# A change to a kernel

A Trainium2 kernel in raw Bass. Each change is traced through the code before it is run; then its result is given, and at the end why.

## The inputs

From the reference program:

~~~python
kernel_name = 'mk_prb_d2_jaxref_r8_7fa0b8'
~~~

The reference program's inputs, by name, type and shape:

~~~text
L0_attn_x: float32 [8, 512, 128]
L0_attn_Wk: float32 [128, 128]
L0_attn_Wq: float32 [128, 128]
L0_attn_Wv: float32 [128, 128]
L0_attn_Wo: float32 [128, 128]
L0_attn_bo: float32 [128]
L0_attn_kln_w: float32 [8]
L0_attn_kln_b: float32 [8]
L0_attn_qln_w: float32 [8]
L0_attn_qln_b: float32 [8]
L0_ffn_norm_gamma: float32 [128]
L0_ffn_slot_norm_gamma: float32 [128]
L0_ffn_slot_embeds: float32 [8, 64, 128]
L0_ffn_w1: float32 [8, 128, 512]
L0_ffn_b1: float32 [8, 512]
L0_ffn_w2: float32 [8, 512, 128]
L0_ffn_b2: float32 [8, 128]
L1_attn_w_q12: float32 [128, 256]
L1_attn_w_k12: float32 [128, 256]
L1_attn_w_v: float32 [128, 128]
L1_attn_lambda_q1: float32 [128]
L1_attn_lambda_k1: float32 [128]
L1_attn_lambda_q2: float32 [128]
L1_attn_lambda_k2: float32 [128]
L1_ffn_ln1_weight: float32 [128]
L1_ffn_ln1_bias: float32 [128]
L1_ffn_ln2_weight: float32 [128]
L1_ffn_ln2_bias: float32 [128]
L1_ffn_qkv_weight: float32 [256, 128]
L1_ffn_proj_weight: float32 [128, 128]
L1_ffn_router_weight: float32 [128, 8]
L1_ffn_moe_w1: float32 [8, 128, 512]
L1_ffn_moe_w2: float32 [8, 512, 128]
~~~

## The kernel

This version passes the check below. Parts that the changes do not touch are left out, as marked.

~~~python
from contextlib import ExitStack
import concourse.bass as bass
from concourse import mybir
ALU = mybir.AluOpType
ACT = mybir.ActivationFunctionType
F32 = mybir.dt.float32
F32R = mybir.dt.float32r
BF16 = mybir.dt.bfloat16
I32 = mybir.dt.int32
X = mybir.AxisListType.X
P = 128
B, T, D = 8, 512, 128
NT = T // P
TILES = B * NT
H, HD = 16, 8
ES, EXP, SLOTS = 512, 8, 64
HID = 512
NJ = HID // P
EPS = 1e-5
NEG = -1.0e30
# ... lines 21 to 27 stand in the diff
class Chain:
    def __init__(self, eng, sem):
        self.eng, self.sem, self.start, self.n, self.it, self.per = eng, sem, 0, 0, 0, 0
    def loop(self, it, per):
        self.start, self.n, self.it, self.per = self.start + self.n, 0, it, per
    def end_loop(self, times):
        assert self.n == self.per, (self.n, self.per)
        self.start, self.n, self.it, self.per = self.start + times * self.per, 0, 0, 0
    def link(self, ins):
        self.n += 1
        ins.then_inc(self.sem, 1)
        self.eng.wait_ge(self.sem, self.it * self.per + (self.start + self.n))
def at(half, par, per, n):
    return half * (2 * per) + (par * per + n)
G = 4
NG = H // G
SL = 32
# ... lines 45 to 72 left out
    def __init__(self, rounds, eng, sem, stream, times=1):
        self.eng, self.sem, self.names, self.times = eng, sem, rounds.streams[stream], times
# ... lines 75 to 93 left out
        for kt in range(NT):
# ... lines 95 to 156 left out
        for c, (turn, hidden, output) in enumerate(((-2.5, 0, 2), (-1.5, 1, 4), (-0.8, 3, 5))):
# ... lines 158 to 164 left out
def build(nc, x_in, wqkv_in, wo_in, bo_in, qlnw_in, qlnb_in, klnw_in, klnb_in, gam_in, sgam_in, slots_in,
          w1_in, b1_in, w2_in, b2_in, wq12_in, wk12_in, wv_in, lams_in,
          lnc_in, wqkv1_in, wproj_in, wr_in, mw1_in, mw2_in, out):
    ctx = ExitStack()
    with ctx:
        def sb(name, shape, dt=F32, at=None):
            return (at or ctx).enter_context(nc.sbuf_tensor(name, shape, dt))
        def sem(name):
            return ctx.enter_context(nc.semaphore(name))
        pair01 = [ctx.enter_context(nc.psum_tensor(f"banks{i}", [P, 2, 512], F32)) for i in range(4)]
        bank = [pair01[i // 2][:, i % 2, :] for i in range(8)]
        banks2 = [pair01[i][:] for i in range(3)]
        x = sb("x", [P, TILES + 2 * NT, D])
        ident = sb("ident", [P, P])
        st = sb("st", [P, TILES + 2 * NT, 2])
        sd = sb("sd", [P, TILES])
        rstd = sb("rstd", [P, TILES])
        bn6 = sb("bn6", [P, 8, 6])
        mv = sb("mv", [P, NT, 2])
        wo = sb("wo", [P, D])
        bo = sb("bo", [P, D])
        eps = sb("eps", [P, 1])
        turns = sem("turns")
        s_x = [sem(f"x_in{c}") for c in range(4)]
        s_w = sem("weights_in")
        s_const = sem("constants_made")
        dve_own, act_own, pool_own = sem("dve_own"), sem("act_own"), sem("pool_own")
        s_var = sem("variance_ready")
        s_sd = sem("deviation_ready")
        s_out = sem("out_written")
        memQ = ctx.enter_context(ExitStack())
        qkv = sb("qkv", [P, TILES, 3 * D], at=memQ)
# ... lines 197 to 241 stand in the diff
        xc = C("xc", [P, NT, D])
        gam, sgam = C("gam", [P, D]), C("sgam", [P, D])
        se, sn = C("se", [P, 4, D]), C("sn", [P, 4, D])
        sns = C("sns", [P, 4, 3])
        snT = C("snT", [P, ES])
        xf = C("xf", [P, TILES + 2 * NT])
        xfa = C("xfa", [P, 3, TILES])
# ... lines 249 to 256 left out
        b1, b2 = C("b1", [P, EXP * NJ]), C("b2", [P, EXP])
        hT = C("hT", [P, NJ, 512])
        pair = C("pair", [P, B, P])
# ... lines 260 to 262 left out
        C_in = sem("C_weights_in")
        C_ss, C_sd, C_snp, C_sns = sem("C_sn_sq"), sem("C_sn_sd"), sem("C_snT_psum"), sem("C_snT_sbuf")
        C_sn = sem("C_sn_ready")
        C_xf = sem("C_xf_sd")
# ... lines 267 to 272 left out
        C_hp, C_hs = sem("C_hidden_psum"), sem("C_hidden_sbuf")
        C_ep, C_es = sem("C_expert_psum"), sem("C_expert_sbuf")
        C_pp, C_ps = sem("C_pair_psum"), sem("C_pair_sbuf")
# ... lines 276 to 281 stand in the diff
        Dm = lambda name, shape, dt=F32, at=memD: sb("D_" + name, shape, dt, at=at)
        y = Dm("y", [P, TILES + 2 * NT, D])
        ao = Dm("ao", [P, TILES, D])
# ... lines 285 to 288 left out
        memD1 = ctx.enter_context(ExitStack())
        D1 = lambda name, shape, dt=F32: Dm(name, shape, dt, memD1)
# ... lines 291 to 370 left out
        memF.close()
        memD.close()
        rows_dram = nc.dram_tensor("rows_dram", (EXP * CAP, RW), F32, kind="Internal").ap()
        y_dram = nc.dram_tensor("y_dram", (2 * B * T, D), F32, kind="Internal").ap()
        block = ctx.enter_context(nc.Block())
        @block.sync
        def _(sp):
# ... lines 378 to 391 stand in the diff
                    "(j p) d -> p j d", p=P)).then_inc(C_w[par], 16)
            expert_weights(0, 0)
            expert_weights(0, 1)
            with sp.Fori(0, B // 2) as hb:
                for par in range(2):
                    sp.wait_ge(C_ta, C_ROUNDS.passed("ta", hb, False, "u", par, 3))
                    sp.dma_start(comb_dram[bass.ds(hb * 2 + par, 1)].squeeze(0),
# ... lines 399 to 406 left out
            with sp.Fori(0, B // 2) as hb:
                for par in range(2):
                    sp.wait_ge(C_op, at(hb, par, NT, NT))
                    sp.dma_start(cst[:, par, :, :].rearrange("p m n -> p (m n)"),
                                 comb_dram[bass.ds(hb * 2 + par, 1)].squeeze(0)).then_inc(C_st[par], 16)
            sp.wait_ge(B_const, 1)
            def spread_keys(it, first):
                skips = [Skip(B_ROUNDS, sp, B_kp[g], f"K{g}", 64) for g in range(NG)] if first else None
                for item in B_ROUNDS.streams["misc"]:
# ... lines 416 to 418 left out
                    sp.wait_ge(B_me, B_ROUNDS.passed("misc", it, item in EARLY, kind, g, 0))
                    for r in range(G):
                        rows = slice(SL * r, SL * r + SL)
                        sp.dma_start(kp[rows, g % NG, r, :].bitcast(F32), kt_[rows, g % 2, :].bitcast(F32)
                                     ).then_inc(B_kp[g % NG], 16)
# ... lines 424 to 428 left out
            for g in range(NG):
                sp.wait_ge(B_kp[g], 64 * 2 * (B // 2 + 2))
            sp.sem_inc(B_end, 1)
            sp.wait_ge(B_end, 5)
# ... lines 433 to 437 left out
            for n in range(4):
                sp.dma_start(lam[:, n, :], lams_in[n, :].partition_broadcast(P)).then_inc(D_in, 16)
# ... lines 440 to 485 left out
        def _(pool):
            g = nc.gpsimd
            own = Chain(pool, pool_own)
            g.memset(eps[:], EPS).then_inc(s_const, 1)
# ... lines 490 to 496 stand in the diff
            own.link(g.memset(mask_q[:], 0.0))
            own.link(g.memset(mask_k[:], 1.0))
            own.link(g.affine_select(out=mask_q[:], in_=mask_q[:], compare_op=ALU.is_ge, fill=NEG, base=0,
                                     pattern=[[-1, P]], channel_multiplier=1))
            own.link(g.affine_select(out=mask_k[:], in_=mask_k[:], compare_op=ALU.is_ge, fill=0.0, base=0,
                                     pattern=[[1, P]], channel_multiplier=-1))
            g.memset(qs[:].bitcast(F32), 0.0)
            own.link(g.memset(ks[:].bitcast(F32), 0.0))
            own.link(g.memset(vp[:], 0.0))
            g.memset(ks[:].bitcast(F32).rearrange("p a t (h s) -> p (a t h) s", s=SL)[:, :, 3 * HD:3 * HD + 2], 1.0)
            own.link(g.memset(vp[:].rearrange("p a t (h s) -> p (a t h) s", s=SL)[:, :, HD:HD + 1], 1.0))
            g.memset(kp[:].bitcast(F32), 0.0).then_inc(B_const, 1)
            pool.wait_ge(B_in, 16 * 4)
# ... lines 510 to 515 left out
            pool.wait_ge(B_const, 1)
            with pool.Fori(0, B // 2) as hb:
                own.loop(hb, 2 * 8)
                for par in range(2):
                    i0 = hb * (2 * NT) + par * NT
                    g_last = NG * par + NG - 1 - PG
                    for n, padded, ready in ((1, ks, B_ks), (0, qs, B_qs)):
                        pool.wait_ge(B_mf, B_ROUNDS.passed("misc", hb, False, "KZ"[1 - n], g_last, 0))
# ... lines 524 to 540 left out
                        g.tensor_tensor(low, flat, dst[:, :, 0:HD].bitcast(F32), ALU.subtract).then_inc(ready, 1)
                        pool.wait_ge(ready, hb * 2 + (par + 1))
                    pool.wait_ge(B_pv, B_ROUNDS.passed("pv", hb, False, "pv", g_last, NT - 1))
# ... lines 544 to 548 left out
                    ins.then_inc(B_v, 1)
                    xb = x[:, bass.ds(i0, NT), :]
                    pool.wait_ge(C_os, TILES + 4)
                    g.tensor_tensor(xb, xb, bo[:].unsqueeze(1).broadcast_to([P, NT, D]), ALU.add).then_inc(B_bo, 1)
# ... lines 553 to 570 left out
            with pool.Fori(0, NT) as j:
                for par in range(2):
# ... lines 573 to 586 left out
                    g.tensor_tensor(sc[:].rearrange("p n t h -> p n t h"), sc[:],
                                    smx[:].unsqueeze(2).broadcast_to([P, 4, S1, H]), ALU.subtract).then_inc(D_sub, 1)
# ... lines 589 to 604 left out
            own.link(g.affine_select(out=tri[:], in_=tri[:], compare_op=ALU.is_gt, fill=0.0, base=0,
                                     pattern=[[1, P]], channel_multiplier=-1))
# ... lines 607 to 610 left out
            for k in range(2):
                g.iota(ids[:, k, :], pattern=[[P, TILES]], base=k * B * T, channel_multiplier=1).then_inc(F_const, 1)
# ... lines 613 to 642 left out
                                in_=yo[:, par, m, :], in_offset=None, bounds_check=2 * B * T - 1, oob_is_err=False
                            ).then_inc(G_zs[par], 16)
        @block.vector
# ... lines 646 to 708 stand in the diff
                for item in C_ROUNDS.order:
                    kind, b, u = item
                    ahead = item in C_ROUNDS.early
# ... lines 712 to 715 left out
                    if kind == "g":
                        wait(C_sp, "s", "s", b - 2, 0)
                        i0 = (it + ahead) * (2 * NT) + b * NT
                        for t in range(NT):
                            ins = v.tensor_scalar(xc[:, t, :], x[:, bass.ds(i0 + t, 1), :].squeeze(1),
                                                  st[:, bass.ds(i0 + t, 1), 0], xf[:, bass.ds(i0 + t, 1)],
# ... lines 722 to 734 left out
                    elif kind == "u" and u >= 4:
                        wait(C_tp, "turn", "u", b, u)
                        if u == 4:
                            wait(C_sp, "s", "s", b - 1, 0)
                        v.tensor_copy(disp[:, :, (u - 4) * P:(u - 3) * P],
                                      bank[C_TURN_BANKS[C_ROUNDS.streams["turn"].index(item) % 3]][:].rearrange(
                                          "p (t n) -> p t n", t=NT)).then_inc(C_td, 1)
                    if first and kind in skips and not (kind == "u" and u < 4):
                        skips[kind].after(item)
            dve_round_c(-1, True)
            with dve.Fori(0, B // 2) as it:
# ... lines 746 to 754 stand in the diff
                    dve.wait_ge(C_ep, at(pr, par, 1, 1) + 1)
                    if par == 0:
                        dve.wait_ge(C_pp, pr * 2 + 2)
                    v.tensor_scalar(pair[:, :, par * SLOTS:(par + 1) * SLOTS],
                                    bank[4 + par][:].rearrange("p (b s) -> p b s", b=B),
                                    b2[:, bass.ds(pr * 2 + par, 1)], None, ALU.add).then_inc(C_es, 1)
            dve.wait_ge(C_crs, 1)
            with dve.Fori(0, B // 2) as hb:
                for par in range(2):
                    for t in range(NT):
                        i = hb * (2 * NT) + (par * NT + t)
                        xi = x[:, bass.ds(i, 1), :].squeeze(1)
                        dve.wait_ge(C_op, at(hb, par, NT, t + 1) + 2 * NT)
                        v.scalar_tensor_tensor(out=xi, in0=bank[t][:, 0:D], scalar=crs[:, bass.ds(i, 1)], in1=xi,
                                               op0=ALU.mult, op1=ALU.add).then_inc(C_os, 1)
            def dve_round(it, first):
                skips = {"q": Skip(B_ROUNDS, dve, B_mx, "q"), "m": Skip(B_ROUNDS, dve, B_md, "m"), "rows": Skip(B_ROUNDS, dve, B_m, "rows")} if first else None
                def max_q(item):
                    _, g, i = item
                    qt, hp = divmod(i, 2)
                    dve.wait_ge(B_s1, B_ROUNDS.passed("q", it, item in EARLY, "q", g, i))
                    v.tensor_reduce(mneg[:, g % 2, qt, 2 * hp:2 * hp + 2], banks2[pair_of_banks(item)][:, :, 0:(qt + 1) * P],
                                    X, ALU.max, negate=True).then_inc(B_mx, 1)
                def max_rows(item):
                    _, g, i = item
                    dve.wait_ge(B_mx, B_ROUNDS.passed("q", it, item in EARLY, "q", g, i))
                    rows = qs[:, g // NG, :, :].rearrange("p t (h s) -> p t h s", s=SL)[:, :, G * (g % NG):G * (g % NG) + G, :]
                    own.link(v.tensor_copy(rows[:, :, :, 3 * HD], mneg[:, g % 2, :, :]))
                    v.tensor_tensor(rows[:, :, :, 3 * HD + 1], mneg[:, g % 2, :, :],
                                    rows[:, :, :, 3 * HD].bitcast(F32), ALU.subtract).then_inc(B_m, 1)
                def masked(item):
                    _, g, kt = item
                    dve.wait_ge(B_ex, B_ROUNDS.passed("k", it, item in EARLY, "k", g, 2 * kt + 1))
                    w = pt[:, :, PT_AT[kt]:PT_AT[kt] + P]
                    v.scalar_tensor_tensor(out=w, in0=w, scalar=BIG, in1=mask_k[:].unsqueeze(1).broadcast_to([P, G, P]),
                                           op0=ALU.min, op1=ALU.mult).then_inc(B_md, 1)
                def normalise(g):
                    dve.wait_ge(B_mf, B_ROUNDS.passed("misc", it, False, "O", g, 0))
                    o = bank[6][:].rearrange("p (t h s) -> p t h s", t=NT, h=G)
                    own.link(v.reciprocal(orc[:], o[:, :, :, HD]))
                    if g % NG == 0:
                        dve.wait_ge(B_mf, B_ROUNDS.passed("misc", it, False, "A", g - 1, 0))
# ... lines 797 to 800 left out
                    dve.sem_inc(B_me, 1)
                def residual(g):
                    dve.wait_ge(B_mf, B_ROUNDS.passed("misc", it, False, "W", g, 0))
                    dve.wait_ge(B_bo, at(it, g // NG, 1, 1))
                    xb = x[:, bass.ds(it * (2 * NT) + (g // NG) * NT, NT), :].rearrange("p t d -> p (t d)")
                    own.link(v.tensor_tensor(xb, bank[6][:], xb, ALU.add))
                    dve.sem_inc(B_me, 1)
# ... lines 808 to 866 left out
            for n in range(2):
                ins = v.tensor_tensor_reduce(out=lam[:, 2 * n, :], in0=lam[:, 2 * n, :], in1=lam[:, 2 * n + 1, :],
                                             scale=1.0, scalar=0.0, op0=ALU.mult, op1=ALU.add,
                                             accum_out=lms[:, n:n + 1])
# ... lines 871 to 1038 left out
            def dve_round_g(it, first):
                skips = {"t": Skip(G_ROUNDS, dve, G_ts, "t"), "y": Skip(G_ROUNDS, dve, G_ys, "y")} if first else None
                for item in G_ROUNDS.order:
# ... lines 1042 to 1046 left out
                    if kind == "t":
# ... lines 1048 to 1059 left out
                        v.tensor_tensor(xl[:, e, cols], xe_c, xh[:, e, cols].bitcast(F32), ALU.subtract).then_inc(G_ts, 1)
# ... lines 1061 to 1074 left out
            with dve.Fori(0, B // 2) as hb:
                own.loop(hb, 2 * 2)
                for par in range(2):
                    dve.wait_ge(G_bk[par], hb * 32 + 32)
                    for k in range(2):
                        for t in range(NT):
                            i = hb * (2 * NT) + (par * NT + t)
                            xi = x[:, bass.ds(i, 1), :].squeeze(1)
                            ins = v.scalar_tensor_tensor(out=xi, in0=back[:, par, k, t, :], scalar=share[:, k, bass.ds(i, 1)],
                                                         in1=xi, op0=ALU.mult, op1=ALU.add)
                        own.link(ins)
                    dve.sem_inc(G_bu, 1)
                    dve.sem_inc(G_xr, 1)
            own.end_loop(B // 2)
        @block.scalar
# ... lines 1090 to 1119 stand in the diff
                skips = {"l": Skip(C_ROUNDS, act, C_ex, "l"), "s": Skip(C_ROUNDS, act, C_ss2, "s"),
                         "ta": Skip(C_ROUNDS, act, C_ta, "ta")} if first else None
                for item in C_ROUNDS.order:
# ... lines 1123 to 1128 left out
                    if kind in "xu":
                        wait(C_tp, "turn", kind, b, u)
                        src = bank[C_TURN_BANKS[C_ROUNDS.streams["turn"].index(item) % 3]][:]
                        if kind == "x":
                            a.copy(xgT[:, b, :], src).then_inc(C_ta, 1)
# ... lines 1134 to 1138 left out
                    elif kind == "l":
                        wait(C_mx, "l", "l", b, u)
                        wait(C_tp, "turn", "u", b - (u < 4), (u - 4) % 8)
                        acc = csum[:, bass.ds((it + ahead) * (2 * NT) + b * NT + u, 1)] if u < 4 else esum[:, u % 4:u % 4 + 1]
                        a.activation(ec[:, u % 4, :], bank[2 + u % 4][:], ACT.Exp, bias=nmax[:, u % 4:u % 4 + 1],
                                     accum_out=acc).then_inc(C_ex, 1)
                    else:
                        wait(C_sp, "s", "s", b, 0)
                        a.copy(slotsT[:, bass.ds(it * 2 + b, 1), :].squeeze(1), bank[6][:]).then_inc(C_ss2, 1)
                    if first:
                        skips["ta" if kind in "xu" else kind].after(item)
# ... lines 1150 to 1155 stand in the diff
                    act.wait_ge(C_ep, at(pr, par, 1, 1))
                    for j in range(NJ):
                        act.wait_ge(C_hp, at(pr, par, NJ, j + 1))
                        a.activation(hT[:, j, :], bank[j][:], ACT.Gelu,
                                     bias=b1[:, bass.ds(pr * (2 * NJ) + (par * NJ + j), 1)]).then_inc(C_hs, 1)
                for q in range(2):
                    act.wait_ge(C_pp, pr * 2 + (q + 1) + 2)
                    a.copy(eo[:, 4 * q:4 * q + 4, bass.ds(pr, 1), :].squeeze(2),
                           bank[6 + q][:].rearrange("p (b d) -> p b d", b=4)).then_inc(C_ps, 1)
            act.wait_ge(C_ps, 8 + 2)
            for n, w in enumerate((qlnw_in, klnw_in, qlnb_in, klnb_in)):
                act.dma_start(ln8[:, n, :], w.partition_broadcast(P)).then_inc(B_in, 16)
            def act_round(it, first):
                skips = {n: Skip(B_ROUNDS, act, s_, n) for n, s_ in (("k", B_ex), ("ot", B_ot), ("misc", B_me))} if first else None
                def turned(item, dst):
                    kind, g, _ = item
                    act.wait_ge(B_mf, B_ROUNDS.passed("misc", it, item in EARLY, kind, g, 0))
                    if kind == "K":
                        act.wait_ge(B_kp[(g - 2) % NG], 64 * B_ROUNDS.passed(f"K{(g - 2) % NG}", it, item in EARLY, "K", g - 2, 0))
                    a.copy(dst, bank[6][:]).then_inc(B_me, 1)
                def expo(item):
                    _, g, i = item
                    kt, hp = divmod(i, 2)
                    act.wait_ge(B_s2, B_ROUNDS.passed("k", it, item in EARLY, "k", g, i))
                    act.wait_ge(B_pv, B_ROUNDS.passed("pv", it, item in EARLY, "pv", g - 1, kt))
                    w = T - kt * P
                    a.activation(pt[:, 2 * hp:2 * hp + 2, PT_AT[kt]:PT_AT[kt] + w], banks2[pair_of_banks(item)][:, :, 0:w],
                                 ACT.Exp).then_inc(B_ex, 1)
                def out_T(item):
                    _, g, kt = item
                    act.wait_ge(B_pv, B_ROUNDS.passed("pv", it, item in EARLY, "pv", g, kt))
                    a.copy(ot[:, g % 2, :], bank[7][:]).then_inc(B_ot, 1)
# ... lines 1188 to 1207 left out
            act.sem_inc(B_end, 1)
            act.wait_ge(B_end, 5)
            act.wait_ge(D_var, 1)
            a.activation(sd[:], sd[:], ACT.Sqrt, bias=eps[:, 0:1]).then_inc(D_sd, 1)
            act.wait_ge(D_var, 2)
            a.activation(var2[:], var2[:], ACT.Sqrt, bias=eps[:, 0:1]).then_inc(D_sd, 1)
# ... lines 1214 to 1228 left out
            def act_round_d(it, first):
                skips = {"y": Skip(D_ROUNDS, act, D_ys, "y"), "misc": Skip(D_ROUNDS, act, D_me, "misc"),
                         "s": Skip(D_ROUNDS, act, D_ex, "s"), "T": Skip(D_ROUNDS, act, D_te, "T")} if first else None
                for item in D_ROUNDS.order:
# ... lines 1233 to 1246 left out
                    elif kind == "s":
                        wait(D_tf, "T", "T", b - 1, n // 2)
                        wait(D_mx, "s", "s", b, n)
                        a.activation(pr_[:, n, :], bank[2 + n % 4][:], ACT.Exp, bias=dmx[:, n:n + 1],
                                     accum_out=dsum[:, n:n + 1]).then_inc(D_ex, 1)
                    elif kind == "T":
                        wait(D_tf, "T", "T", b, n)
                        wait(D_wf, "w", "w", b - (n < 2), (n - 2) % NT)
                        a.copy(dfT[:, n % 2, :], bank[1][:]).then_inc(D_te, 1)
                    elif kind == "ge":
                        act.wait_ge(D_sub, at(it, b, 1, 1))
                        a.activation(sc[:], sc[:], ACT.Exp, scale=float(HD) ** -0.5).then_inc(D_se, 1)
# ... lines 1259 to 1265 left out
            a.activation(oms[:], oms[:], ACT.Sqrt, bias=eps[:, 0:1]).then_inc(D_rms, 1)
            act.wait_ge(D_rms, 2)
            act.sem_inc(F_aof, 2)
            with act.Fori(0, B // 2) as hb:
                for par in range(2):
                    act.wait_ge(F_aof, at(hb, par, 1, 1))
                    a.copy(aos[:, par], ao[:, bass.ds(hb * (2 * NT) + par * NT, NT), :]).then_inc(F_ao, 1)
                for par in range(2):
                    act.wait_ge(F_aof, at(hb, par, 1, 1) + 2)
                    a.copy(aoT[:, par, :], bank[par][:]).then_inc(F_at, 1)
            act.wait_ge(F_var, 1)
            a.activation(sd[:], sd[:], ACT.Sqrt, bias=eps[:, 0:1]).then_inc(F_sd, 1)
            act.sem_inc(F_rp, 2)
            with act.Fori(0, B // FQ) as hq:
                for q in range(FQ):
# ... lines 1281 to 1285 left out
                    a.copy(xs[:, q, 1, :, 0:D], xs[:, q, 0, :, 0:D]).then_inc(F_x2, 1)
# ... lines 1287 to 1311 left out
                        act.dma_start(back[:, par, k, :, :], y_dram[bass.ds(hb * (2 * T) + (par * T + k * B * T), T), :]
                                      .rearrange("(t p) d -> p t d", p=P)).then_inc(G_bk[par], 16)
        @block.tensor
# ... lines 1315 to 1342 stand in the diff
                for item in C_ROUNDS.order:
                    kind, b, u = item
                    ahead = item in C_ROUNDS.early
# ... lines 1346 to 1349 left out
                    if kind in "xu":
                        before, earlier = C_ROUNDS.place_before("turn", item, 3, first)
# ... lines 1352 to 1368 left out
                    elif kind == "l":
# ... lines 1370 to 1376 left out
                        t_.matmul(bank[2 + u % 4][:], left, right, start=True, stop=True).then_inc(C_lg, 1)
# ... lines 1378 to 1394 left out
            with pe.Fori(0, EXP // 2) as pr:
                for par in range(2):
# ... lines 1397 to 1403 left out
                    for j in range(NJ):
                        pe.wait_ge(C_hs, at(pr, par, NJ, j + 1) + 4)
                        ins = t_.matmul(bank[4 + par][:], w2[:, par, j, :], hT[:, j, :], start=(j == 0),
# ... lines 1407 to 1409 left out
                for bb in range(B):
                    if bb % 4 == 0:
                        pe.wait_ge(C_ps, pr * 2 + (bb // 4 + 1))
                    ins = t_.transpose(bank[6 + bb // 4][:, (bb % 4) * P:(bb % 4 + 1) * P], pair[:, bb, :], ident[:])
                    if bb % 4 == 3:
# ... lines 1415 to 1420 stand in the diff
                    pe.wait_ge(C_st[par], hb * 16 + 16)
                    for t in range(NT):
                        pe.wait_ge(C_os, at(hb, par, NT, t + 1))
                        for m in range(4):
                            ins = t_.matmul(bank[t][:, 0:D], cst[:, par, m, t * P:(t + 1) * P],
                                            eo[:, bass.ds(hb * 2 + par, 1), m, :].squeeze(1), start=(m == 0),
                                            stop=(m == 3))
                        ins.then_inc(C_op, 1)
            def pe_round(it, first):
                def batches(item):
                    return it * 2 + (2 * (item in EARLY) + item[1] // NG + 1)
                def free_banks(item):
                    before, earlier = B_ROUNDS.place_before("unit", item, 3, first)
                    if before:
                        pe.wait_ge(B_mx if before[0] == "q" else B_ex,
                                   B_ROUNDS.value(before[0], it, before, earlier))
                    return pair_of_banks(item)
                def scores_q(item):
# ... lines 1439 to 1441 left out
                    if i == 0:
                        pe.wait_ge(B_me, B_ROUNDS.passed("misc", it, item in EARLY, "Q", g, 0))
                        pe.wait_ge(B_kp[g % NG], 64 * B_ROUNDS.passed(f"K{g % NG}", it, item in EARLY, "K", g, 0))
# ... lines 1445 to 1450 left out
                    ins.then_inc(B_s1, 1)
                def scores_k(item):
                    _, g, i = item
                    kt, hp = divmod(i, 2)
                    ring = free_banks(item)
                    if i == 0:
                        pe.wait_ge(B_me, B_ROUNDS.passed("misc", it, item in EARLY, "Z", g, 0))
# ... lines 1458 to 1461 left out
                    ins.then_inc(B_s2, 1)
                def weigh_values(item):
                    _, g, kt = item
                    pe.wait_ge(B_md, B_ROUNDS.passed("m", it, item in EARLY, "m", g, kt))
                    if kt == 0:
                        if g % NG == 0:
                            pe.wait_ge(B_v, batches(item))
                        pe.wait_ge(B_ot, B_ROUNDS.passed("ot", it, item in EARLY, "pv", g - 1, NT - 1))
# ... lines 1470 to 1474 left out
                    ins.then_inc(B_pv, 1)
# ... lines 1476 to 1728 left out
~~~

## The check

Each version is built for the chip and then run in the instruction-level simulator with its race detector on. The run must end, and the outputs must be finite and agree with the reference within bounds. A version can fail by a data race, a semaphore race, a deadlock, NaN or inf, wrong values, a read of memory that it has not written, or a refusal by the build. The simulator fills memory that was never written with NaN and refuses most reads of bytes that still belong to an earlier tile.

## Change 1, to the kernel above

~~~diff
--- before.py
+++ after.py
@@ -21,7 +21,8 @@
 BIG = 3.0e38
 PT_AT = (0, T, 2 * T - P, 3 * T - 3 * P)
 KV, S1 = 8, 8
-NA = TILES // 2
+CHUNK = 8
+PAIRS = TILES // 2
 A_TURN_BANKS = (0, 1, 6, 7)
 RW = D + 1
 CAP = 1280
@@ -197,45 +198,18 @@
         rst8 = sb("rst8", [P, TILES, 2 * H], at=memQ)
         memA = ctx.enter_context(ExitStack())
         wqkv = sb("wqkv", [P, 3 * D], at=memA)
+        wcen = sb("wcen", [P, 3 * D], at=memA)
         wsum = sb("wsum", [P, 2 * H], at=memA)
-        xnA = sb("xnA", [P, 4, D], at=memA)
-        xTA = sb("xTA", [P, 4, P], at=memA)
+        centre = sb("centre", [P, P], at=memA)
+        xTA = sb("xTA", [P, 4, 2 * P], at=memA)
         sqA = sb("sqA", [P, 4, 2 * D], at=memA)
-        A_wc = sem("A_weights_centred")
-        A_xn = sem("A_xn_ready")
+        A_win, A_wc, A_wp, A_ws = sem("A_weights_in"), sem("A_weights_centred"), sem("A_weights_in_psum"), sem("A_weights_in_sbuf")
+        A_rs = sem("A_rstd_of_chunk")
         A_xTp, A_xTs = sem("A_xT_in_psum"), sem("A_xT_in_sbuf")
         A_qp, A_qs = sem("A_qkv_in_psum"), sem("A_qkv_in_sbuf")
         A_sq, A_ss = sem("A_squares_ready"), sem("A_squares_summed")
-        A_var, A_sd = sem("A_all_summed"), sem("A_deviation_ready")
+        A_sd = sem("A_deviation_ready")
         A_done = sem("A_rstd_ready")
-        memA.close()
-        memB = ctx.enter_context(ExitStack())
-        Bm = lambda name, shape, dt=F32: sb("B_" + name, shape, dt, at=memB)
-        identb = Bm("identb", [P, P], BF16)
-        mask_q, mask_k = Bm("mask_q", [P, P], BF16), Bm("mask_k", [P, P])
-        lnw, lnb = Bm("lnw", [P, 2, D]), Bm("lnb", [P, 2, D])
-        ln8 = Bm("ln8", [P, 4, HD])
-        n1 = Bm("n1", [P, NT, D])
-        qs, ks = Bm("qs", [P, 2, NT, H * SL], F32R), Bm("ks", [P, 2, NT, H * SL], F32R)
-        vp = Bm("vp", [P, 2, NT, H * SL])
-        kp = Bm("kp", [P, NG, G, T], F32R)
-        kt_ = Bm("kt", [P, 2, T], F32R)
-        qt1, qt2 = Bm("qt1", [P, 2, T], F32R), Bm("qt2", [P, 2, T], F32R)
-        mneg = Bm("mneg", [P, 2, NT, G])
-        pt = Bm("pt", [P, G, NT * (NT + 1) // 2 * P])
-        ot = Bm("ot", [P, 2, T])
-        orc = Bm("orc", [P, NT, G])
-        atok = Bm("atok", [P, NT, D])
-        aT = Bm("aT", [P, T])
-        B_in, B_const = sem("B_ln_in"), sem("B_constants")
-        B_ks, B_qs, B_v, B_bo = sem("B_k_split"), sem("B_q_split"), sem("B_v_padded"), sem("B_bo_added")
-        B_mf, B_me = sem("B_misc_full"), sem("B_misc_empty")
-        B_kp = [sem(f"B_kp{i}") for i in range(NG)]
-        B_s1, B_mx, B_m = sem("B_scores_q"), sem("B_max"), sem("B_max_in_q")
-        B_s2, B_ex = sem("B_scores_k"), sem("B_exp")
-        B_md, B_pv, B_ot = sem("B_masked"), sem("B_pv"), sem("B_o_in_sbuf")
-        B_end = sem("B_over")
-        memB.close()
         memC = ctx.enter_context(ExitStack())
         C = lambda name, shape, dt=F32: sb("C_" + name, shape, dt, at=memC)
         ec = C("ec", [P, 4, 512])
@@ -276,6 +250,34 @@
         C_st, C_op, C_os = [sem("C_staged_even"), sem("C_staged_odd")], sem("C_out_psum"), sem("C_out_sbuf")
         C_crs = sem("C_sums_inverted")
         memC.close()
+        memA.close()
+        memB = ctx.enter_context(ExitStack())
+        Bm = lambda name, shape, dt=F32: sb("B_" + name, shape, dt, at=memB)
+        identb = Bm("identb", [P, P], BF16)
+        mask_q, mask_k = Bm("mask_q", [P, P], BF16), Bm("mask_k", [P, P])
+        lnw, lnb = Bm("lnw", [P, 2, D]), Bm("lnb", [P, 2, D])
+        ln8 = Bm("ln8", [P, 4, HD])
+        n1 = Bm("n1", [P, NT, D])
+        qs, ks = Bm("qs", [P, 2, NT, H * SL], F32R), Bm("ks", [P, 2, NT, H * SL], F32R)
+        vp = Bm("vp", [P, 2, NT, H * SL])
+        kp = Bm("kp", [P, NG, G, T], F32R)
+        kt_ = Bm("kt", [P, 2, T], F32R)
+        qt1, qt2 = Bm("qt1", [P, 2, T], F32R), Bm("qt2", [P, 2, T], F32R)
+        mneg = Bm("mneg", [P, 2, NT, G])
+        pt = Bm("pt", [P, G, NT * (NT + 1) // 2 * P])
+        ot = Bm("ot", [P, 2, T])
+        orc = Bm("orc", [P, NT, G])
+        atok = Bm("atok", [P, NT, D])
+        aT = Bm("aT", [P, T])
+        B_in, B_const = sem("B_ln_in"), sem("B_constants")
+        B_ks, B_qs, B_v, B_bo = sem("B_k_split"), sem("B_q_split"), sem("B_v_padded"), sem("B_bo_added")
+        B_mf, B_me = sem("B_misc_full"), sem("B_misc_empty")
+        B_kp = [sem(f"B_kp{i}") for i in range(NG)]
+        B_s1, B_mx, B_m = sem("B_scores_q"), sem("B_max"), sem("B_max_in_q")
+        B_s2, B_ex = sem("B_scores_k"), sem("B_exp")
+        B_md, B_pv, B_ot = sem("B_masked"), sem("B_pv"), sem("B_o_in_sbuf")
+        B_end = sem("B_over")
+        memB.close()
         comb_dram = nc.dram_tensor("comb_dram", (B, P, 4 * T), F32, kind="Internal").ap()
         memQ.close()
         memD = ctx.enter_context(ExitStack())
@@ -378,14 +380,10 @@
             for c in range(4):
                 sp.dma_start(x[:, 8 * c:8 * c + 8, :], x_in[8 * c * P:(8 * c + 8) * P, :].rearrange(
                     "(i p) d -> p i d", p=P)).then_inc(s_x[c], 16)
-            sp.dma_start(wqkv[:], wqkv_in).then_inc(s_w, 16)
             sp.dma_start(wo[:], wo_in).then_inc(s_w, 16)
             sp.dma_start(bo[:], bo_in.partition_broadcast(P)).then_inc(s_w, 16)
-            sp.dma_start(gam[:], gam_in.partition_broadcast(P)).then_inc(C_in, 16)
-            sp.dma_start(sgam[:], sgam_in.partition_broadcast(P)).then_inc(C_in, 16)
-            sp.dma_start(se[:], slots_in.rearrange("(i p) d -> p i d", p=P)).then_inc(C_in, 16)
-            sp.dma_start(b1[:], b1_in).then_inc(C_in, 16)
-            sp.dma_start(b2[:], b2_in).then_inc(C_in, 16)
+            sp.dma_start(b1[:], b1_in).then_inc(s_w, 16)
+            sp.dma_start(b2[:], b2_in).then_inc(s_w, 16)
             def expert_weights(pr, par):
                 sp.dma_start(w1[:, par, :], w1_in[bass.ds(pr * (2 * P) + par * P, P), :]).then_inc(C_w[par], 16)
                 sp.dma_start(w2[:, par, :, :], w2_in[bass.ds(pr * (2 * HID) + par * HID, HID), :].rearrange(
@@ -490,7 +488,16 @@
             own.link(g.memset(ident[:], 0.0))
             g.affine_select(out=ident[:], in_=ident[:], compare_op=ALU.not_equal, fill=1.0, base=0,
                             pattern=[[-1, P]], channel_multiplier=1).then_inc(s_const, 1)
+            own.link(g.memset(centre[:], -1.0 / D))
+            g.affine_select(out=centre[:], in_=centre[:], compare_op=ALU.not_equal, fill=1.0 - 1.0 / D, base=0,
+                            pattern=[[-1, P]], channel_multiplier=1).then_inc(s_const, 1)
+            for n in range(TILES):
+                pool.wait_ge(A_qs, n + 1)
+                if n >= 4:
+                    pool.wait_ge(A_ss, n - 3)
+                g.tensor_tensor(sqA[:, n % 4, :], qkv[:, n, 0:2 * D], qkv[:, n, 0:2 * D], ALU.mult).then_inc(A_sq, 1)
             pool.wait_ge(C_ps, 8 + 2)
+            pool.wait_ge(s_w, 16 * 4)
             for par in range(2):
                 pool.wait_ge(C_cw[par], 16 * (B // 2) + 16)
             own.link(g.tensor_copy(identb[:], ident[:]))
@@ -646,63 +653,65 @@
         def _(dve):
             v = nc.vector
             own = Chain(dve, dve_own)
-            dve.wait_ge(s_w, 16 * 3)
+            dve.wait_ge(A_win, 16)
             w8 = wqkv[:, 0:2 * D].rearrange("p (h c) -> p h c", c=HD)
             own.link(v.tensor_reduce(wsum[:], w8, X, ALU.add))
             own.link(v.tensor_scalar(wsum[:], wsum[:], -1.0 / HD, None, ALU.mult))
             v.tensor_tensor(w8, w8, wsum[:].unsqueeze(2).broadcast_to([P, 2 * H, HD]), ALU.add).then_inc(A_wc, 1)
-            for c in range(4):
-                dve.wait_ge(s_x[c], 16)
-                for i in range(8):
-                    ins = v.bn_stats(bn6[:, i, :], x[:, 8 * c + i, :])
-                own.link(ins)
-                for i in range(8):
-                    ins = v.bn_aggr(st[:, 8 * c + i, :], bn6[:, i, :])
-                own.link(ins)
-            v.tensor_copy(sd[:], st[:, 0:TILES, 1]).then_inc(s_var, 1)
-            dve.wait_ge(s_sd, 1)
-            own.link(v.reciprocal(rstd[:], sd[:]))
-            dve.sem_inc(A_xTp, 4)
-            with dve.Fori(0, TILES // NA) as it:
-                for step in range(NA + 4):
-                    n = it * NA + step
-                    if step < NA:
-                        dve.wait_ge(A_xTp, n + 1)
-                        v.tensor_scalar(xnA[:, step % 4, :], x[:, bass.ds(n, 1), :].squeeze(1),
-                                        st[:, bass.ds(n, 1), 0], rstd[:, bass.ds(n, 1)],
-                                        ALU.subtract, ALU.mult).then_inc(A_xn, 1)
-                    if 3 <= step < NA + 3:
-                        dve.wait_ge(A_qp, n - 3 + 5)
-                        v.tensor_copy(qkv[:, bass.ds(n - 3, 1), :].squeeze(1), bank[2 + (step - 3) % 4][:, 0:3 * D]
-                                      ).then_inc(A_qs, 1)
-                    if step >= 4:
-                        dve.wait_ge(A_sq, n - 4 + 1)
-                        v.tensor_reduce(rst8[:, bass.ds(n - 4, 1), :].squeeze(1),
-                                        sqA[:, step % 4, :].rearrange("p (h c) -> p h c", c=HD), X, ALU.add
-                                        ).then_inc(A_ss, 1)
-            dve.wait_ge(A_sd, 1)
-            dve.wait_ge(C_in, 16 * 5)
-            for i in range(4):
-                ins = v.tensor_tensor_reduce(out=sn[:, i, :], in0=se[:, i, :], in1=se[:, i, :], scale=1.0, scalar=0.0,
-                                             op0=ALU.mult, op1=ALU.add, accum_out=sns[:, i, 0:1])
-            ins.then_inc(C_ss, 1)
-            dve.wait_ge(C_sd, 1)
-            own.link(v.tensor_scalar(sns[:, :, 2], sns[:, :, 1], 1e-12, None, ALU.max))
-            own.link(v.reciprocal(sns[:, :, 0], sns[:, :, 2]))
-            own.link(v.tensor_scalar(sns[:, :, 0], sns[:, :, 0], float(D) ** 0.5, None, ALU.mult))
-            for i in range(4):
-                ins = v.scalar_tensor_tensor(out=sn[:, i, :], in0=se[:, i, :], scalar=sns[:, i, 0:1], in1=sgam[:],
-                                             op0=ALU.mult, op1=ALU.mult)
-            ins.then_inc(C_sn, 1)
-            dve.wait_ge(C_xf, 1)
-            own.link(v.tensor_tensor(xfa[:, 1, :], xfa[:, 0, :], rstd[:], ALU.mult))
-            own.link(v.tensor_scalar(xfa[:, 1, :], xfa[:, 1, :], 1e-12, None, ALU.max))
-            own.link(v.reciprocal(xfa[:, 2, :], xfa[:, 1, :]))
-            own.link(v.scalar_tensor_tensor(out=xf[:, 0:TILES], in0=xfa[:, 2, :], scalar=float(D) ** 0.5, in1=rstd[:],
-                                            op0=ALU.mult, op1=ALU.mult))
+            def summed(n):
+                dve.wait_ge(A_sq, n + 1)
+                v.tensor_reduce(rst8[:, n, :], sqA[:, n % 4, :].rearrange("p (h c) -> p h c", c=HD), X, ALU.add
+                                ).then_inc(A_ss, 1)
+            def slot_squares():
+                dve.wait_ge(C_in, 16 * 3)
+                for i in range(4):
+                    ins = v.tensor_tensor_reduce(out=sn[:, i, :], in0=se[:, i, :], in1=se[:, i, :], scale=1.0, scalar=0.0,
+                                                 op0=ALU.mult, op1=ALU.add, accum_out=sns[:, i, 0:1])
+                ins.then_inc(C_ss, 1)
+            def slots_normed():
+                dve.wait_ge(C_sd, 1)
+                own.link(v.tensor_scalar(sns[:, :, 2], sns[:, :, 1], 1e-12, None, ALU.max))
+                own.link(v.reciprocal(sns[:, :, 0], sns[:, :, 2]))
+                own.link(v.tensor_scalar(sns[:, :, 0], sns[:, :, 0], float(D) ** 0.5, None, ALU.mult))
+                for i in range(4):
+                    ins = v.scalar_tensor_tensor(out=sn[:, i, :], in0=se[:, i, :], scalar=sns[:, i, 0:1], in1=sgam[:],
+                                                 op0=ALU.mult, op1=ALU.mult)
+                ins.then_inc(C_sn, 1)
+            def token_factors():
+                dve.wait_ge(C_xf, 1)
+                own.link(v.tensor_tensor(xfa[:, 1, :], xfa[:, 0, :], rstd[:], ALU.mult))
+                own.link(v.tensor_scalar(xfa[:, 1, :], xfa[:, 1, :], 1e-12, None, ALU.max))
+                own.link(v.reciprocal(xfa[:, 2, :], xfa[:, 1, :]))
+                own.link(v.scalar_tensor_tensor(out=xf[:, 0:TILES], in0=xfa[:, 2, :], scalar=float(D) ** 0.5, in1=rstd[:],
+                                                op0=ALU.mult, op1=ALU.mult))
             v.memset(x[:, TILES:TILES + 2 * NT, :], 0.0)
             v.memset(st[:, TILES:TILES + 2 * NT, :], 0.0)
             own.link(v.memset(xf[:, TILES:TILES + 2 * NT], 0.0))
+            n = 0
+            for c in range(4):
+                mine = slice(CHUNK * c, CHUNK * c + CHUNK)
+                dve.wait_ge(s_x[c], 16)
+                for i in range(CHUNK):
+                    ins = v.bn_stats(bn6[:, i, :], x[:, CHUNK * c + i, :])
+                own.link(ins)
+                for i in range(CHUNK):
+                    ins = v.bn_aggr(st[:, CHUNK * c + i, :], bn6[:, i, :])
+                own.link(ins)
+                v.tensor_copy(sd[:, mine], st[:, mine, 1]).then_inc(s_var, 1)
+                if c == 1:
+                    slot_squares()
+                elif c == 2:
+                    slots_normed()
+                dve.wait_ge(s_sd, c + 1)
+                v.reciprocal(rstd[:, mine], sd[:, mine]).then_inc(A_rs, 1)
+                while n < CHUNK * c - 4:
+                    summed(n)
+                    n += 1
+            dve.wait_ge(A_rs, 4)
+            token_factors()
+            while n < TILES:
+                summed(n)
+                n += 1
             def dve_round_c(it, first):
                 skips = {"g": Skip(C_ROUNDS, dve, C_xg, "g"), "l": Skip(C_ROUNDS, dve, C_mx, "l"),
                          "c": Skip(C_ROUNDS, dve, C_sc, "c"), "u": Skip(C_ROUNDS, dve, C_td, "td")} if first else None
@@ -746,9 +755,11 @@
                 own.loop(it, 2 * (2 + 4))
                 dve_round_c(it, False)
             own.end_loop(B // 2)
+            dve.wait_ge(A_sd, 1)
             dve.wait_ge(C_ex, 16 * (B // 2 + 2))
             v.reciprocal(crs[:], csum[:, 0:TILES]).then_inc(C_crs, 1)
             v.reciprocal(rst8[:], rst8[:]).then_inc(A_done, 1)
+            dve.wait_ge(s_w, 16 * 4)
             dve.sem_inc(C_pp, 2)
             with dve.Fori(0, EXP // 2) as pr:
                 for par in range(2):
@@ -1090,30 +1101,44 @@
         def _(act):
             a = nc.scalar
             own = Chain(act, act_own)
+            act.dma_start(wqkv[:], wqkv_in).then_inc(A_win, 16)
+            act.dma_start(gam[:], gam_in.partition_broadcast(P)).then_inc(C_in, 16)
+            act.dma_start(sgam[:], sgam_in.partition_broadcast(P)).then_inc(C_in, 16)
+            act.dma_start(se[:], slots_in.rearrange("(i p) d -> p i d", p=P)).then_inc(C_in, 16)
             act.wait_ge(s_const, 2)
-            act.wait_ge(s_var, 1)
-            a.activation(sd[:], sd[:], ACT.Sqrt, bias=eps[:, 0:1]).then_inc(s_sd, 1)
-            act.sem_inc(A_ss, 4)
-            act.sem_inc(A_qp, 4)
-            with act.Fori(0, TILES // NA) as it:
-                for step in range(NA + 3):
-                    n = it * NA + step
-                    if step < NA:
-                        act.wait_ge(A_xTp, n + 5)
-                        act.wait_ge(A_qp, n + 1)
-                        a.copy(xTA[:, step % 4, :], bank[A_TURN_BANKS[step % 4]][:, 0:P]).then_inc(A_xTs, 1)
-                    if step >= 3:
-                        act.wait_ge(A_qs, n - 3 + 5)
-                        act.wait_ge(A_ss, n - 3 + 1)
-                        a.activation(sqA[:, (step - 3) % 4, :], qkv[:, bass.ds(n - 3, 1), 0:2 * D].squeeze(1), ACT.Square
-                                     ).then_inc(A_sq, 1)
-            act.wait_ge(A_ss, TILES + 4)
-            a.activation(rst8[:], rst8[:], ACT.Sqrt, bias=eps[:, 0:1], scale=1.0 / HD).then_inc(A_sd, 1)
-            act.wait_ge(C_ss, 1)
-            a.activation(sns[:, :, 1], sns[:, :, 0], ACT.Sqrt).then_inc(C_sd, 1)
+            def turned(pair):
+                act.wait_ge(A_xTp, pair + 1)
+                if pair >= 4:
+                    act.wait_ge(A_qp, 2 * (pair - 4) + 2)
+                a.copy(xTA[:, pair % 4, :], bank[A_TURN_BANKS[pair % 4]][:, 0:2 * P]).then_inc(A_xTs, 1)
+            def deviations(c):
+                mine = slice(CHUNK * c, CHUNK * c + CHUNK)
+                act.wait_ge(s_var, c + 1)
+                a.activation(sd[:, mine], sd[:, mine], ACT.Sqrt, bias=eps[:, 0:1]).then_inc(s_sd, 1)
+            def projected(n):
+                if n % CHUNK == 0:
+                    act.wait_ge(A_rs, n // CHUNK + 1)
+                act.wait_ge(A_qp, n + 1)
+                a.activation(qkv[:, n, :], bank[2 + n % 4][:, 0:3 * D], ACT.Identity, scale=rstd[:, n:n + 1]).then_inc(A_qs, 1)
+            turned(0)
+            turned(1)
+            act.wait_ge(A_wp, 1)
+            a.copy(wcen[:], bank[5][:, 0:3 * D]).then_inc(A_ws, 1)
+            deviations(0)
+            for n in range(TILES):
+                if n % 2 == 0 and n // 2 + 2 < PAIRS:
+                    turned(n // 2 + 2)
+                projected(n)
+                if n % CHUNK == 4 and n // CHUNK < 3:
+                    deviations(n // CHUNK + 1)
+                if n == 14:
+                    act.wait_ge(C_ss, 1)
+                    a.activation(sns[:, :, 1], sns[:, :, 0], ACT.Sqrt).then_inc(C_sd, 1)
             a.activation(xfa[:, 0, :], st[:, 0:TILES, 1], ACT.Sqrt, scale=float(D)).then_inc(C_xf, 1)
             act.wait_ge(C_snp, 1)
             a.copy(snT[:], bank[0][:]).then_inc(C_sns, 1)
+            act.wait_ge(A_ss, TILES)
+            a.activation(rst8[:], rst8[:], ACT.Sqrt, bias=eps[:, 0:1], scale=1.0 / HD).then_inc(A_sd, 1)
             for par in range(2):
                 act.sem_inc(C_cw[par], 16)
             def act_round_c(it, first):
@@ -1150,6 +1175,7 @@
             act_round_c(-1, True)
             with act.Fori(0, B // 2) as it:
                 act_round_c(it, False)
+            act.wait_ge(s_w, 16 * 4)
             act.sem_inc(C_ep, 1)
             with act.Fori(0, EXP // 2) as pr:
                 for par in range(2):
@@ -1315,28 +1341,36 @@
         def _(pe):
             t_ = nc.tensor
             pe.wait_ge(s_const, 2)
+            def turn(pair):
+                if pair % (CHUNK // 2) == 0:
+                    pe.wait_ge(s_x[pair // (CHUNK // 2)], 16)
+                if pair >= 4:
+                    pe.wait_ge(A_xTs, pair - 3)
+                for i in range(2):
+                    ins = t_.transpose(bank[A_TURN_BANKS[pair % 4]][:, i * P:(i + 1) * P], x[:, 2 * pair + i, :], ident[:])
+                ins.then_inc(A_xTp, 1)
+            turn(0)
+            turn(1)
+            pe.wait_ge(s_const, 3)
             pe.wait_ge(A_wc, 1)
-            pe.sem_inc(A_xTs, 4)
-            pe.sem_inc(A_qs, 4)
-            pe.wait_ge(A_wc, 1)
-            with pe.Fori(0, TILES // NA) as it:
-                for step in range(NA + 2):
-                    n = it * NA + step
-                    if step < NA:
-                        pe.wait_ge(A_xn, n + 1)
-                        pe.wait_ge(A_xTs, n + 1)
-                        t_.transpose(bank[A_TURN_BANKS[step % 4]][:, 0:P], xnA[:, step % 4, :], ident[:]).then_inc(A_xTp, 1)
-                    if step >= 2:
-                        pe.wait_ge(A_xTs, n - 2 + 5)
-                        pe.wait_ge(A_qs, n - 2 + 1)
-                        t_.matmul(bank[2 + (step - 2) % 4][:, 0:3 * D], xTA[:, (step - 2) % 4, :], wqkv[:], start=True,
-                                  stop=True).then_inc(A_qp, 1)
+            t_.matmul(bank[5][:, 0:3 * D], centre[:], wqkv[:], start=True, stop=True).then_inc(A_wp, 1)
+            turn(2)
+            pe.wait_ge(A_ws, 1)
+            for n in range(TILES):
+                if n % 2 == 0 and n // 2 + 3 < PAIRS:
+                    turn(n // 2 + 3)
+                pe.wait_ge(A_xTs, n // 2 + 1)
+                if n >= 4:
+                    pe.wait_ge(A_qs, n - 3)
+                t_.matmul(bank[2 + n % 4][:, 0:3 * D], xTA[:, n // 2 % 4, n % 2 * P:(n % 2 + 1) * P], wcen[:], start=True,
+                          stop=True).then_inc(A_qp, 1)
             pe.wait_ge(C_sn, 1)
-            pe.wait_ge(A_xTs, TILES + 4)
+            pe.wait_ge(A_xTs, PAIRS)
             for i in range(4):
                 ins = t_.transpose(bank[0][:, i * P:(i + 1) * P], sn[:, i, :], ident[:])
             ins.then_inc(C_snp, 1)
             pe.wait_ge(C_sns, 1)
+            pe.wait_ge(A_qs, TILES)
             def pe_round_c(it, first):
                 skips = {"turn": Skip(C_ROUNDS, pe, C_tp, "turn"), "l": Skip(C_ROUNDS, pe, C_lg, "l"),
                          "s": Skip(C_ROUNDS, pe, C_sp, "s")} if first else None
@@ -1415,6 +1449,7 @@
                         ins.then_inc(C_pp, 1)
             skips = {n: Skip(B_ROUNDS, pe, s_, n) for n, s_ in (("q", B_s1), ("k", B_s2), ("pv", B_pv), ("misc", B_mf))}
             pe.wait_ge(C_ps, 8 + 2)
+            pe.wait_ge(s_w, 16 * 4)
             pe.sem_inc(C_os, 4)
             with pe.Fori(0, B // 2) as hb:
                 for par in range(2):
~~~

### Trace

1. The hunks in order:
   - Constants: `NA` goes; `CHUNK = 8` and `PAIRS = 16` come.
   - Allocation: `memA` gains `wcen` and `centre`, `xTA` widens to 256 columns, and `xnA` goes. `memA` stays open under `memC`, and `memB` is laid out after both close. `A_xn` and `A_var` go; `A_win`, `A_wp`, `A_ws`, `A_rs` come.
   - sync: `wqkv`, `gam`, `sgam`, `se` leave this queue; `b1`, `b2` count on `s_w`, now 64.
   - gpsimd: `centre` is built with a third `s_const`; 32 squarings go into `sqA`; a wait on `s_w` 64 is added.
   - vector: statistics come in four chunks, sums are interleaved, and the slot norm is interleaved. Waits on `A_sd` and `s_w` are added later.
   - scalar: four DMAs, transpose copies by pair, and projection with `scale=rstd`.
   - tensor: raw `x` is transposed in pairs, `centre` times `wqkv` goes to bank 5, and projections go to banks 2..5. A wait on `s_w` is added.

2. Space. `memA` is 1536+1536+128+512+4096+4096 = 11904 bytes, and it now lies below `memC`. Base (about 22.9 KB) and `qkv` plus `rst8` (53248) stay. The size of `memC` is partly in omitted lines, so the total cannot be formed. `memB` is about 128 KB from the same base and already fits. The printed parts of `memC`, with shapes inferred from their uses, are near 100 KB, so `memA` plus these stays below `memB`. No overflow is shown. Close order C, A, then B is last in, first out.

3. Does the new layout let phase B overwrite live bytes? Pool's B memsets start after `pool.wait_ge(C_ps, 8 + 2)` and run through `kp`, 87168 bytes above `memQ`. The output matmuls can still be reading `cst` and `eo` then. Anything in `memC` read that late had to lie above the early memsets; adding 11904 only moves it up. Later B tensors (`kt_`, `pt`) follow the tensor engine's output loop in its program order. For `memA`, the last reads are `wcen` and `centre` by matmuls counted on `A_qp` and `A_wp`, and `sqA` by sums counted on `A_ss`, which scalar awaits with `act.wait_ge(A_ss, TILES)` before its C rounds and hence before any `C_ps`. This is ordered.

4. `s_const`. Three increments exist, yet scalar and tensor still wait for 2. Could eps and `centre` satisfy it without `ident`? All three come from Pool; the Trainium skill says its queue is strict FIFO and an instruction completes only when all eight cores finish. `centre`'s increment therefore follows `ident`'s. The matmul reading `centre` has `pe.wait_ge(s_const, 3)`. The memset of `centre` is linked before its affine_select, so this is closed.

5. Weights. The DMA of `wqkv` counts on `A_win`; vector waits 16, edits the q,k columns, and increments `A_wc`; tensor waits for it. `centre` is 1-1/128 on the diagonal and -1/128 elsewhere, symmetric, so bank 5 holds (I-J/D)W. Then x·(I-J/D)W equals (x-mean)·W. Head centring acts on columns and commutes. The output partition is the token, so `scale=rstd[:, n:n + 1]` supplies the remaining factor. The algebra matches the old version.

6. Bank 5 and `wcen`. The scalar copy gives `A_ws`, and tensor waits for it before projection 0. Tile 3 is the first to reuse bank 5, so both the PSUM reuse and the `wcen` read are covered.

7. Transpose ring. Banks are 0,1,6,7. `turn(4)` at n=2 waits `A_xTs` 1, the copy of pair 0. `turned(4)` at scalar n=4 waits `A_qp` 2, projections 0 and 1, the readers of `xTA` slot 0. Middle: `turned(9)` at n=14 needs `A_xTp` 10 (issued at tensor n=12) and `A_qp` 12, exactly slot 1's readers 10 and 11. Last: `turn(15)` at n=24 waits `A_xTs` 12, and `turned(15)` at n=26 waits `A_qp` 24. Pair 8 waits `s_x[2]`, and its tiles 16,17 start chunk 2. Two transposes write disjoint columns of one bank and neither accumulates.

8. Projection ring. Matmul n≥4 waits `A_qs` n-3, the evacuation of n-4. At n=31 that is 28. Scalar waits `A_qp` n+1. `rstd` is guarded by `A_rs` 1,2,3,4 at n=0,8,16,24. SBUF scale with a PSUM input is legal on scalar.

9. Squares. Pool n=4 waits `A_ss` 1, the sum that read slot 0; n=31 waits 28. Vector waits `A_sq` n+1. Pool touches only SBUF here. `qkv` is now written by scalar; Pool sees it through `A_qs`, and vector through `A_sq`.

10. Is there a cycle among scalar, vector and Pool? Start: scalar does pairs 0,1, then `A_wp`, which needs vector's weight work, tensor and Pool's `centre`, built before Pool waits on any other engine; `deviations(0)` then frees `A_rs` 1. Vector chunk 1 waits `s_sd` 2, given after projection 4, which needs only `A_rs` 1. Chunk 2 puts `s_var` 3 out first, then `slots_normed` waits `C_sd`. Scalar gives it at n=14, after `deviations(2)` at n=12 has its `s_var` 3; projections 8..14 need `A_rs` 2, already given. Sums up to 11 follow. Chunk 3 waits `s_sd` 4, given at n=20 with `A_rs` 3. Its sums reach 19 and need squares only up to `A_qs` 20. Projections never wait on sums, so Pool lagging behind blocks nothing.

11. The tail. `token_factors` waits `C_xf`, sent after projection 31, which needs `A_rs` 4, already given. Scalar then waits `C_snp`; tensor needs `C_sn` (given in chunk 2) and `A_xTs` 16. Tensor then waits `C_sns` and `A_qs` 32, so banks 2..5 are free for C. Scalar waits `A_ss` 32; the remaining sums depend on Pool alone. No cycle.

12. Same-engine reads in vector. `bn_stats` and `bn_aggr` are linked; the copy is not, but it raises `s_var`, which scalar awaits before it gives the `s_sd` that vector awaits. `bn6` of the next chunk follows a linked `bn_aggr`. `dve.wait_ge(A_rs, 4)` precedes the factors' use of `rstd`. Pads of `x`, `st`, `xf` are memset before a linked memset. The reciprocal of `rst8` now has `dve.wait_ge(A_sd, 1)` before it, and `A_done` follows.

13. DMA counters. `C_in` carries exactly three DMAs and is awaited at 48. `s_w` carries four and is awaited at 64 by Pool (`bo`), vector (`b2`), scalar (`b1`) and tensor (`wo`). No printed wait takes a partial count. Omitted lines naming `NA` or a removed semaphore cannot be checked.

14. No fault was found. The riskiest new access is the reuse of `xTA` by pairs, closed by `act.wait_ge(A_qp, 2 * (pair - 4) + 2)`; next is `wcen` through bank 5, closed by `pe.wait_ge(A_ws, 1)`. The remaining doubt is the unseen part of `memC`. The forecast is a pass.

Verdict before the run: it passes the check (chance of passing: 86 in 100).

### Result

The version passed the check. It also gave the right result on a Trainium2 chip.

## Why change 1 passed

A near version failed with a semaphore race:

~~~text
SemaphoreRace: DVE (I-1347) waits for semaphore $125 C_weights_in >= 48, which can be met by Activation (I-4577) (incremented it to 16), Activation (I-4578) (incremented it to 32), Activation (I-4579) (incremented it to 48) and also by Activation (I-4579) (incremented it to 48), SP (I-58) (incremented it to 64), SP (I-59) (incremented it to 80): on hardware the wait may pass after either.
~~~

From that version to this one (the hunks that bear on the fault; 4 others are left out):

~~~diff
--- before.py
+++ after.py
@@ -383,6 +383,6 @@
             sp.dma_start(wo[:], wo_in).then_inc(s_w, 16)
             sp.dma_start(bo[:], bo_in.partition_broadcast(P)).then_inc(s_w, 16)
-            sp.dma_start(b1[:], b1_in).then_inc(C_in, 16)
-            sp.dma_start(b2[:], b2_in).then_inc(C_in, 16)
+            sp.dma_start(b1[:], b1_in).then_inc(s_w, 16)
+            sp.dma_start(b2[:], b2_in).then_inc(s_w, 16)
             def expert_weights(pr, par):
                 sp.dma_start(w1[:, par, :], w1_in[bass.ds(pr * (2 * P) + par * P, P), :]).then_inc(C_w[par], 16)
@@ -498,4 +498,5 @@
                 g.tensor_tensor(sqA[:, n % 4, :], qkv[:, n, 0:2 * D], qkv[:, n, 0:2 * D], ALU.mult).then_inc(A_sq, 1)
             pool.wait_ge(C_ps, 8 + 2)
+            pool.wait_ge(s_w, 16 * 4)
             for par in range(2):
                 pool.wait_ge(C_cw[par], 16 * (B // 2) + 16)
@@ -759,4 +760,5 @@
             v.reciprocal(crs[:], csum[:, 0:TILES]).then_inc(C_crs, 1)
             v.reciprocal(rst8[:], rst8[:]).then_inc(A_done, 1)
+            dve.wait_ge(s_w, 16 * 4)
             dve.sem_inc(C_pp, 2)
             with dve.Fori(0, EXP // 2) as pr:
@@ -1174,4 +1176,5 @@
             with act.Fori(0, B // 2) as it:
                 act_round_c(it, False)
+            act.wait_ge(s_w, 16 * 4)
             act.sem_inc(C_ep, 1)
             with act.Fori(0, EXP // 2) as pr:
@@ -1447,4 +1450,5 @@
             skips = {n: Skip(B_ROUNDS, pe, s_, n) for n, s_ in (("q", B_s1), ("k", B_s2), ("pv", B_pv), ("misc", B_mf))}
             pe.wait_ge(C_ps, 8 + 2)
+            pe.wait_ge(s_w, 16 * 4)
             pe.sem_inc(C_os, 4)
             with pe.Fori(0, B // 2) as hb:
~~~

`slot_squares()` waits `dve.wait_ge(C_in, 16 * 3)` before it reads `se`, and `slots_normed()` later reads `sgam` on the same wait. That is safe only if 48 can come from nothing but the three scalar-queue loads of `gam`, `sgam` and `se`. The line that keeps it right is `sp.dma_start(b1[:], b1_in).then_inc(s_w, 16)`, with its twin for `b2`.

In the near version those two loads counted on `C_in`. The total was 80 while the vector engine waited for 48, and nothing ordered the two sync-queue loads after that wait or after the three scalar-queue loads, so increments from SP (I-58) and SP (I-59) mixed with Activation (I-4577) to (I-4579). That is the ambiguity the message reports. The kernel before the change put all five loads on `C_in` and waited `16 * 5`, the full total, which is unambiguous.

The rule comes from the message: a wait must not be one that different increments can meet. The Trainium skill supports it: DMAs from different issuing engines share the same 16 DMA engines, nothing orders them across those engines, and concurrent DMAs sharing a semaphore can fill a partial count early.

Now `C_in` totals 48. `s_w` totals 64, and every printed new wait on it asks for 64, before `bo`, `b2`, `b1` and `wo` are used. Moving the load of `wqkv` from `s_w` to its own `A_win` likewise keeps a scalar-queue load apart from the sync-queue loads on `s_w`; the message does not name those semaphores.

The trace in hindsight. The forecast was right. Step 13 decided it: three loads on `C_in` awaited at 48, four on `s_w` awaited at 64.

Step 10 is false in "Projections never wait on sums, so Pool lagging behind blocks nothing". `projected(16)` waits `A_rs` 3, which vector reaches only after sums 0..3; `projected(24)` waits `A_rs` 4, after sums 0..11. A slow Pool can therefore stall projections. No cycle follows: those sums need `A_qs` 12, and projections 0..11 need only `A_rs` 2.

Steps 2 and 3 rest on left-out parts of `memC`: its total size, and where `cst` and `eo` lie. The pass settles that the layout builds and that the checker reports no overlap fault. Step 14 ranked `xTA` reuse and `wcen` as riskiest, while the demonstrated risk was the `C_in` count.

To carry over. When a change moves some DMAs of one semaphore to another issuing queue or lowers its wait, total every increment on it and check that each wait asks for the full count, or that every increment it does not count is ordered after the wait or after the increments it counts.
